# Third PSUM bank for the row-maximum scores, and a rearranged Vector engine start-up

A Trainium2 kernel in raw Bass, reviewed for correctness before it was run.

## The reference

~~~python
import numpy as np
import jax
import jax.numpy as jnp
def _softmax(x, axis=-1):
    return jax.nn.softmax(x, axis=axis)
def _gelu(x):
    return jax.nn.gelu(x, approximate=True)
def _silu(x):
    return jax.nn.silu(x)
def _sigmoid(x):
    return jax.nn.sigmoid(x)
def _layernorm(x, axis=-1, eps=1e-05):
    m = jnp.mean(x, axis=axis, keepdims=True)
    v = jnp.var(x, axis=axis, keepdims=True)
    return (x - m) / jnp.sqrt(v + eps)
def _scatter_add(tgt, idx, src, axis=0):
    return tgt.at[idx].add(src)
def _segment_sum(src, seg, n):
    return jax.ops.segment_sum(src, seg, n)
kernel_name = 'mk_seq_preln_d1_jaxref_r8_27d99e'
def setup_inputs(seed: int=0):
    np.random.seed(seed)
    _w = jnp.asarray
    def _L0_attn_setup():
        import jax, jax.numpy as jnp
        import numpy as np
        HIDDEN = 128
        HEADS = 16
        HEAD = HIDDEN // HEADS
        def _ternary_weight(key, shape):
            g = jax.random.normal(key, shape, dtype=jnp.float32)
            return jnp.where(jnp.abs(g) < 0.6, 0.0, jnp.sign(g)).astype(jnp.float32)
        def _tlin(x, w, s, b):
            return jnp.einsum('bsh,oh->bso', x, w) * s + b
        key = jax.random.key(seed)
        ks = jax.random.split(key, 10)
        x = jax.random.normal(ks[0], (2, 256, HIDDEN), dtype=jnp.float32)
        d = {'x': x}
        names = ['q', 'k', 'v', 'o']
        for i, n in enumerate(names):
            d[f'w_{n}'] = _ternary_weight(ks[1 + i], (HIDDEN, HIDDEN))
            d[f's_{n}'] = jnp.float32(0.02)
            d[f'b_{n}'] = jax.random.normal(ks[5 + i], (HIDDEN,), dtype=jnp.float32) * 0.02
        return d
    _L0_attn_in = _L0_attn_setup()
    def _L0_ffn_setup():
        import jax, jax.numpy as jnp
        import numpy as np
        NUM_TRUE = 8
        NUM_NULL = 2
        NUM_EXPERTS = NUM_TRUE + NUM_NULL
        TOP_K = 2
        key = jax.random.key(seed)
        k0, k1, k2 = jax.random.split(key, 3)
        B, S, D = (4, 256, 128)
        inputs = jax.random.normal(k0, (B, S, D), dtype=jnp.float32)
        gate_w = jax.random.normal(k1, (NUM_EXPERTS, D), dtype=jnp.float32) * 0.02
        gate_b = jnp.zeros((NUM_EXPERTS,), dtype=jnp.float32)
        expert_w = jax.random.normal(k2, (NUM_TRUE, D, D), dtype=jnp.float32) * 0.02
        expert_b = jnp.zeros((NUM_TRUE, D), dtype=jnp.float32)
        return {'inputs': inputs, 'gate_w': gate_w, 'gate_b': gate_b, 'expert_w': expert_w, 'expert_b': expert_b}
    _L0_ffn_in = _L0_ffn_setup()
    _d = {'L0_attn_x': _L0_attn_in['x'], 'L0_attn_w_q': _L0_attn_in['w_q'], 'L0_attn_s_q': _L0_attn_in['s_q'], 'L0_attn_b_q': _L0_attn_in['b_q'], 'L0_attn_w_k': _L0_attn_in['w_k'], 'L0_attn_s_k': _L0_attn_in['s_k'], 'L0_attn_b_k': _L0_attn_in['b_k'], 'L0_attn_w_v': _L0_attn_in['w_v'], 'L0_attn_s_v': _L0_attn_in['s_v'], 'L0_attn_b_v': _L0_attn_in['b_v'], 'L0_attn_w_o': _L0_attn_in['w_o'], 'L0_attn_s_o': _L0_attn_in['s_o'], 'L0_attn_b_o': _L0_attn_in['b_o'], 'L0_ffn_gate_w': _L0_ffn_in['gate_w'], 'L0_ffn_gate_b': _L0_ffn_in['gate_b'], 'L0_ffn_expert_w': _L0_ffn_in['expert_w'], 'L0_ffn_expert_b': _L0_ffn_in['expert_b']}
    _x0 = _d['L0_attn_x']
    _d['L0_attn_x'] = jax.random.normal(jax.random.fold_in(jax.random.key(seed), 1), (8, 512, 128), dtype=_x0.dtype)
    del _x0
    return _d
def reference(L0_attn_x, L0_attn_w_q, L0_attn_s_q, L0_attn_b_q, L0_attn_w_k, L0_attn_s_k, L0_attn_b_k, L0_attn_w_v, L0_attn_s_v, L0_attn_b_v, L0_attn_w_o, L0_attn_s_o, L0_attn_b_o, L0_ffn_gate_w, L0_ffn_gate_b, L0_ffn_expert_w, L0_ffn_expert_b):
    def _L0_attn_ref(x, w_q, s_q, b_q, w_k, s_k, b_k, w_v, s_v, b_v, w_o, s_o, b_o):
        import jax, jax.numpy as jnp
        import numpy as np
        HIDDEN = 128
        HEADS = 16
        HEAD = HIDDEN // HEADS
        def _ternary_weight(key, shape):
            g = jax.random.normal(key, shape, dtype=jnp.float32)
            return jnp.where(jnp.abs(g) < 0.6, 0.0, jnp.sign(g)).astype(jnp.float32)
        def _tlin(x, w, s, b):
            return jnp.einsum('bsh,oh->bso', x, w) * s + b
        B, S, H = x.shape
        def split_heads(t):
            return t.reshape(B, S, HEADS, HEAD).transpose(0, 2, 1, 3)
        q = split_heads(_tlin(x, w_q, s_q, b_q))
        k = split_heads(_tlin(x, w_k, s_k, b_k))
        v = split_heads(_tlin(x, w_v, s_v, b_v))
        scores = jnp.einsum('bhqd,bhkd->bhqk', q, k) / jnp.sqrt(jnp.float32(HEAD))
        attn = jax.nn.softmax(scores, axis=-1)
        ctx = jnp.einsum('bhqk,bhkd->bhqd', attn, v)
        ctx = ctx.transpose(0, 2, 1, 3).reshape(B, S, H)
        return _tlin(ctx, w_o, s_o, b_o)
    def _L0_ffn_ref(inputs, gate_w, gate_b, expert_w, expert_b):
        import jax, jax.numpy as jnp
        import numpy as np
        NUM_TRUE = 8
        NUM_NULL = 2
        NUM_EXPERTS = NUM_TRUE + NUM_NULL
        TOP_K = 2
        D = inputs.shape[-1]
        x = inputs.reshape(-1, D)
        gate_logits = x @ gate_w.T + gate_b
        gate_probs = jax.nn.softmax(gate_logits, axis=-1)
        weights, selected = jax.lax.top_k(gate_probs, TOP_K)
        true_mask = selected < NUM_TRUE
        true_weights = weights * true_mask
        denom = true_weights.sum(axis=-1, keepdims=True)
        denom = jnp.where(denom > 0, denom, jnp.ones_like(denom))
        norm_w = (true_weights / denom).astype(x.dtype)
        one_hot = jax.nn.one_hot(selected, NUM_EXPERTS, dtype=norm_w.dtype)
        combine_w = jnp.einsum('tk,tke->te', norm_w, one_hot)[:, :NUM_TRUE]
        expert_out = jnp.einsum('td,edh->teh', x, expert_w) + expert_b[None, :, :]
        out = jnp.einsum('te,teh->th', combine_w, expert_out)
        return out.reshape(inputs.shape[:-1] + (out.shape[-1],))
    x = L0_attn_x
    x = x + _L0_attn_ref(_layernorm(x, axis=-1), L0_attn_w_q, L0_attn_s_q, L0_attn_b_q, L0_attn_w_k, L0_attn_s_k, L0_attn_b_k, L0_attn_w_v, L0_attn_s_v, L0_attn_b_v, L0_attn_w_o, L0_attn_s_o, L0_attn_b_o)
    x = x + _L0_ffn_ref(_layernorm(x, axis=-1), L0_ffn_gate_w, L0_ffn_gate_b, L0_ffn_expert_w, L0_ffn_expert_b)
    return x
_drawn_inputs = setup_inputs
def setup_inputs(seed=0):
    import zlib
    import numpy as np
    out = dict(_drawn_inputs(seed))
    spreads = {'L0_ffn_gate_b': (0.0, 0.1), 'L0_ffn_expert_b': (0.0, 0.1)}
    factors = {'L0_attn_w_q': 8.0,
     'L0_attn_b_q': 8.0,
     'L0_attn_w_k': 8.0,
     'L0_attn_b_k': 8.0,
     'L0_attn_w_v': 7.414,
     'L0_attn_b_v': 8.0,
     'L0_attn_w_o': 6.257}
    for name, (base, spread) in spreads.items():
        noise = np.random.default_rng([zlib.crc32(name.encode()), seed]).standard_normal(out[name].shape)
        drawn = base * np.exp(spread * noise) if base else spread * noise
        out[name] = jnp.asarray(drawn.astype(out[name].dtype))
    for name, factor in factors.items():
        out[name] = (out[name] * factor).astype(out[name].dtype)
    return out
~~~

## The kernel before

This version passed the check below.

~~~python
from contextlib import ExitStack
import numpy as np
import concourse.bass as bass
from concourse import mybir
F32 = mybir.dt.float32
BF16 = mybir.dt.bfloat16
ALU = mybir.AluOpType
ACT = mybir.ActivationFunctionType
AX_X = mybir.AxisListType.X
P = 128
EPS = 1e-5
HEADS, HD = 16, 8
TOPW = 10
NE = 8
ROWS_QK = 6 * HD
ROW_MAX = P - 3
SLOTS = 64
GATE_STEPS = 22
W_DMAS = 5
POOL_SETUP_EB = 10
DVE_SETUP = 2
LOADS = 12
BF16_ONES = float(np.array([0x3F803F80], np.uint32).view(np.float32)[0])
Q_TERMS = (0, 0, 0, 1, 1, 2)
K_TERMS = (0, 1, 2, 0, 1, 0)
TASKS = (
    (5, "rows1", "A"), (7, "xn_t", "F"), (8, "ctx3", "T"), (9, "q", "F"), (11, "k", "F"),
    (13, "ctx_t", "T"), (14, "v", "F"), (16, "proj", "T"), (21, "rows2", "A"), (23, "ctx0", "A"),
    (28, "xn2_t", "T"), (31, "logits", "T"), (37, "rows3", "A"), (39, "ctx1", "A"),
    (43, "e0a", "T"), (45, "e0b", "T"), (47, "e1a", "T"), (49, "e1b", "T"), (51, "e2a", "T"),
    (52, "e2b", "T"), (54, "rows0", "F"), (56, "ctx2", "A"), (58, "e3a", "T"), (60, "e3b", "T"),
)
DESK = {name: n % 2 for n, (_, name, _) in enumerate(TASKS)}
PE_SLOT = {slot: name for slot, name, _ in TASKS}
WHO = {name: who for _, name, who in TASKS}
W_QK, W_V, W_O, W_GATE, W_END = 0, 2 * P, 3 * P, 4 * P, 4 * P + TOPW
V_BV, V_BO, V_BG, V_SCALES, V_END = 0, 4 * P, 5 * P, 5 * P + TOPW, 5 * P + TOPW + 4
def build(nc, x, weights, experts, vectors, qk_biases, expert_b, out):
    B, S, D = x.shape
    QT = S // P
    assert D == P and S == 512 and HEADS * HD == D and experts.shape[1] == NE * D
    def present(b):
        return {"A": 0 <= b < B, "F": b + 1 < B, "T": b >= 1}
    def uses(b, desk):
        return sum(present(b)[who] for _, name, who in TASKS if DESK[name] == desk)
    def place(b, name, inner):
        desk = DESK[name]
        first = 1 if inner else b
        here = present(first)
        n = sum(uses(bb, desk) for bb in range(-1, first))
        for _, other, who in TASKS:
            if other == name:
                break
            n += here[who] and DESK[other] == desk
        return n + (b - 1) * uses(1, desk) if inner else n
    ctx = ExitStack()
    with ctx:
        def sb(name, shape, dt=F32):
            return ctx.enter_context(nc.sbuf_tensor(name, shape, dt))
        def ps(name):
            return ctx.enter_context(nc.psum_tensor(name, [P, 512], F32))
        def sem(name):
            return ctx.enter_context(nc.semaphore(name))
        st_bank = [ps(f"st_bank{i}") for i in range(2)]
        s_bank = [ps(f"s_bank{i}") for i in range(2)]
        pv_bank = ps("pv_bank")
        desk_bank = [ps(f"desk_bank{i}") for i in range(2)]
        identity = sb("identity", [P, P])
        identity_bf = sb("identity_bf", [P, P], BF16)
        w_all = sb("w_all", [P, W_END])
        w_qk_t = w_all[:, W_QK:W_V].rearrange("i (n o) -> i n o", n=2)
        w_v_t = w_all[:, W_V:W_O]
        w_o_t = w_all[:, W_O:W_GATE]
        gate_t = w_all[:, W_GATE:W_END]
        w_exp = sb("w_exp", [P, NE * P])
        vec_all = sb("vec_all", [P, V_END])
        b_v_all = vec_all[:, V_BV:V_BO]
        b_o_all = vec_all[:, V_BO:V_BG]
        gate_b_all = vec_all[:, V_BG:V_SCALES]
        scales = vec_all[:, V_SCALES:V_END]
        eb_rows = sb("eb_rows", [3, NE * P], BF16)
        ones3 = sb("ones3", [3, P], BF16)
        qk_scale = sb("qk_scale", [P, 2])
        qk_bias_nat = sb("qk_bias_nat", [P, 2])
        qk_bias = sb("qk_bias", [P, 2])
        neg_half = sb("neg_half", [P, QT])
        zeros = sb("zeros", [P, QT, 4])
        order = sb("order", [P, QT, TOPW])
        x_all = sb("x_all", [P, B * QT, P])
        stats = sb("stats", [P, QT, 6])
        mean_var = sb("mean_var", [P, QT, 2])
        var_eps = sb("var_eps", [P, QT])
        rstd = sb("rstd", [P, QT])
        x_centred = sb("x_centred", [P, QT, P])
        xn = sb("xn", [P, QT, P])
        xn_t = sb("xn_t", [P, S])
        qk_full = sb("qk_full", [P, 2, S])
        qk_rest = sb("qk_rest", [P, 2, S])
        qk_parts = sb("qk_parts", [P, 2, 3, S], BF16)
        q_rows = [sb(f"q_rows{i}", [P, HEADS, S], BF16) for i in range(2)]
        k_rows = [sb(f"k_rows{i}", [P, HEADS, S], BF16) for i in range(2)]
        v_ones = [sb(f"v_ones{i}", [P, QT, HEADS, 32]) for i in range(2)]
        neg_max = sb("neg_max", [P, 2, QT, 4])
        neg_rest = sb("neg_rest", [P, QT, 4])
        max_parts = sb("max_parts", [P, 2, QT, 12], BF16)
        max_rows = sb("max_rows", [12, 2, S], BF16)
        probs = sb("probs", [P, 8, S])
        ctx_raw = sb("ctx_raw", [P, 2, S])
        inv_sum = sb("inv_sum", [P, QT, 4])
        ctx_tok = sb("ctx_tok", [P, QT, P])
        ctx_t = sb("ctx_t", [P, S])
        x_bias = sb("x_bias", [P, QT, P])
        x1 = sb("x1", [P, QT, P])
        stats2 = sb("stats2", [P, QT, 6])
        mean_var2 = sb("mean_var2", [P, QT, 2])
        var_eps2 = sb("var_eps2", [P, QT])
        rstd2 = sb("rstd2", [P, QT])
        x1_centred = sb("x1_centred", [P, QT, P])
        xn2 = sb("xn2", [P, QT, P])
        xn2_t = sb("xn2_t", [P, S])
        logits = sb("logits", [P, QT, TOPW])
        g4 = sb("g4", [P, 10, QT])
        g10 = sb("g10", [P, 10, QT, TOPW])
        true_w = sb("true_w", [P, QT, NE])
        chosen = sb("chosen", [P, QT, NE])
        combine_w = sb("combine_w", [P, QT, NE])
        prod = sb("prod", [P, 2, NE, P])
        eb_row = prod[0:1, 0, :, :].rearrange("p e d -> p (e d)")
        eb_rest = prod[0:1, 1, :, :].rearrange("p e d -> p (e d)")
        eb_parts = sb("eb_parts", [1, 3, NE * P], BF16)
        sum4 = sb("sum4", [P, 4, P])
        sum2 = sb("sum2", [P, 2, P])
        sum1 = sb("sum1", [P, P])
        y = sb("y", [P, QT, P])
        w_loaded = sem("w_loaded")
        x0_loaded = sem("x0_loaded")
        x_loaded = sem("x_loaded")
        pool_setup = sem("pool_setup")
        dve_setup = sem("dve_setup")
        eb_loaded = sem("eb_loaded")
        rows_cleared = sem("rows_cleared")
        filled = [sem("desk0_filled"), sem("desk1_filled")]
        emptied = [sem("desk0_emptied"), sem("desk1_emptied")]
        ln1 = sem("ln1")
        ln1_centred = sem("ln1_centred")
        xn_ready = sem("xn_ready")
        qk_split = sem("qk_split")
        rows_qk = sem("rows_qk")
        s_filled = sem("s_filled")
        max_done = sem("max_done")
        max_split = sem("max_split")
        rows_max = sem("rows_max")
        st_filled = sem("st_filled")
        exp_done = sem("exp_done")
        pv_done = sem("pv_done")
        pv_taken = sem("pv_taken")
        inv_done = sem("inv_done")
        xb_ready = sem("xb_ready")
        x1_ready = sem("x1_ready")
        ln2 = sem("ln2")
        ln2_centred = sem("ln2_centred")
        xn2_ready = sem("xn2_ready")
        gate = sem("gate")
        gate_exp = sem("gate_exp")
        mixed = sem("mixed")
        y_free = sem("y_free")
        block = ctx.enter_context(nc.Block())
        def wait(eng, semaphore, count):
            if not (isinstance(count, int) and count <= 0):
                eng.wait_ge(semaphore, count)
        def wait_filled(eng, b, name, inner):
            wait(eng, filled[DESK[name]], place(b, name, inner) + 1)
        def wait_emptied(eng, b, name, inner):
            wait(eng, emptied[DESK[name]], place(b, name, inner) + 1)
        def bodies(eng, body):
            body(-1, 1, False)
            body(0, 0, False)
            with eng.Fori(1, B - 2, 2) as b:
                body(b, 1, True)
                body(b + 1, 0, True)
            body(B - 1, 1, False)
            body(B, 0, False)
        def clear_rows(eng, par):
            eng.memset(q_rows[par][:, :, :].bitcast(F32), 0.0).then_inc(rows_cleared, 1)
            eng.memset(k_rows[par][:, :, :].bitcast(F32), BF16_ONES).then_inc(rows_cleared, 1)
        def parts_of(b, inner):
            return (True, True, True) if inner else tuple(present(b)[w] for w in "AFT")
        @block.sync
        def _(sync):
            x_v = x.rearrange("b (p t) d -> p b (t d)", p=P)
            out_v = out.rearrange("b (p t) d -> p b (t d)", p=P)
            sync.dma_start(x_all[:, 0:QT, :], x_v[:, 0, :]).then_inc(x0_loaded, 16)
            sync.dma_start(w_all[:, :], weights).then_inc(w_loaded, 16)
            sync.dma_start(vec_all[:, :], vectors.partition_broadcast(P)).then_inc(w_loaded, 16)
            sync.dma_start(qk_bias_nat[:, :], qk_biases).then_inc(w_loaded, 16)
            sync.dma_start(eb_row, expert_b.rearrange("(a e) h -> a (e h)", a=1)).then_inc(w_loaded, 16)
            sync.dma_start(w_exp[:, :], experts).then_inc(w_loaded, 16)
            for b in range(1, B):
                sync.dma_start(x_all[:, b * QT:(b + 1) * QT, :], x_v[:, b, :]).then_inc(x_loaded, 16)
            sync.wait_ge(pool_setup, POOL_SETUP_EB)
            sync.dma_start(eb_rows[:, :], eb_parts[:, :, :]).then_inc(eb_loaded, 16)
            def put_max_rows(b, g, par, inner):
                name = f"rows{g}"
                wait_emptied(sync, b - (g == 0), name, inner)
                sync.dma_start(q_rows[par][ROW_MAX:P, 4 * g:4 * g + 4, :], max_rows[:, g % 2, :]).then_inc(rows_max, 16)
            def body(b, par, inner):
                A, F, T = parts_of(b, inner)
                if A:
                    put_max_rows(b, 1, par, inner)
                if F:
                    wait(sync, st_filled, SLOTS * b)
                    if not inner:
                        wait(sync, rows_cleared, 2 * (b + 2) if b < 1 else 4)
                    for n, (rows, terms) in enumerate(((q_rows[1 - par], Q_TERMS), (k_rows[1 - par], K_TERMS))):
                        wait(sync, qk_split, 6 * (b + 1) + 3 * n + 3)
                        for t, part in enumerate(terms):
                            sync.dma_start(rows[HD * t:HD * t + HD, :, :], qk_parts[:, n, part, :]).then_inc(rows_qk, 16)
                if A:
                    put_max_rows(b, 2, par, inner)
                    put_max_rows(b, 3, par, inner)
                if F:
                    put_max_rows(b + 1, 0, 1 - par, inner)
                if T:
                    wait(sync, mixed, 1 + 16 * b)
                    sync.dma_start(out_v[:, bass.ds(b - 1, 1), :], y[:, :, :].rearrange("p (a t) d -> p a (t d)", a=1))\
                        .then_inc(y_free, 16)
            bodies(sync, body)
            sync.wait_ge(y_free, 16 * (B + 1))
        @block.gpsimd
        def _(pool):
            pool.memset(identity[:, :], 0.0).then_inc(pool_setup, 1)
            pool.wait_ge(pool_setup, 1)
            pool.affine_select(out=identity[:, :], in_=identity[:, :], compare_op=ALU.not_equal, fill=1.0,
                               base=0, pattern=[[-1, P]], channel_multiplier=1).then_inc(pool_setup, 1)
            pool.wait_ge(pool_setup, 2)
            pool.tensor_copy(identity_bf[:, :], identity[:, :]).then_inc(pool_setup, 1)
            pool.wait_ge(w_loaded, W_DMAS * 16)
            pool.tensor_copy(eb_parts[:, 0, :], eb_row).then_inc(pool_setup, 1)
            pool.wait_ge(pool_setup, 4)
            pool.tensor_tensor(eb_parts[:, 1, :], eb_row, eb_parts[:, 0, :], ALU.subtract)\
                .then_inc(pool_setup, 1)
            pool.tensor_tensor(eb_rest, eb_row, eb_parts[:, 0, :], ALU.subtract)\
                .then_inc(pool_setup, 1)
            pool.wait_ge(pool_setup, 6)
            pool.tensor_tensor(eb_parts[:, 2, :], eb_rest, eb_parts[:, 1, :], ALU.subtract)\
                .then_inc(pool_setup, 1)
            pool.memset(ones3[:, :], 1.0).then_inc(pool_setup, 1)
            for n in range(TOPW):
                last = pool.memset(order[:, :, n:n + 1], float(TOPW - n))
            last.then_inc(pool_setup, 1)
            pool.wait_ge(pool_setup, 9)
            pool.memset(zeros[:, :, :], 0.0)
            pool.memset(neg_half[:, :], -0.5).then_inc(pool_setup, 1)
            pool.wait_ge(pool_setup, 10)
            def split_max(b, g):
                n = 4 * b + g
                r = g % 2
                whole = neg_max[:, r, :, :]
                def part(k):
                    return max_parts[:, r, :, 4 * k:4 * k + 4]
                wait(pool, max_done, 16 * (n + 1))
                pool.tensor_tensor(part(0), whole, zeros[:, :, :], ALU.add).then_inc(max_split, 1)
                pool.wait_ge(max_split, 4 * n + 1)
                pool.tensor_tensor(part(1), whole, part(0), ALU.subtract).then_inc(max_split, 1)
                pool.tensor_tensor(neg_rest[:, :, :], whole, part(0), ALU.subtract).then_inc(max_split, 1)
                pool.wait_ge(max_split, 4 * n + 3)
                pool.tensor_tensor(part(2), neg_rest[:, :, :], part(1), ALU.subtract).then_inc(max_split, 1)
            def per_token(v):
                return v.unsqueeze(2).to_broadcast([P, QT, P])
            def mix(b, t):
                n = 1 + 16 * (b - 1) + 4 * t
                if t == 0:
                    wait(pool, y_free, 16 * b)
                pool.tensor_tensor(sum4[:, :, :], prod[:, t % 2, 0:4, :], prod[:, t % 2, 4:8, :], ALU.add).then_inc(mixed, 1)
                pool.wait_ge(mixed, n + 1)
                pool.tensor_tensor(sum2[:, :, :], sum4[:, 0:2, :], sum4[:, 2:4, :], ALU.add).then_inc(mixed, 1)
                pool.wait_ge(mixed, n + 2)
                pool.tensor_tensor(sum1[:, :], sum2[:, 0, :], sum2[:, 1, :], ALU.add).then_inc(mixed, 1)
                pool.wait_ge(mixed, n + 3)
                pool.tensor_tensor(y[:, t, :], sum1[:, :], x1[:, t, :], ALU.add).then_inc(mixed, 1)
            def body(b, par, inner):
                A, F, T = parts_of(b, inner)
                if not inner and b == 0:
                    pool.wait_ge(x_loaded, 16 * (B - 1))
                if A:
                    split_max(b, 1)
                if F:
                    wait(pool, ln1, 3 * (b + 1) + 2)
                    pool.tensor_tensor(x_centred[:, :, :], x_all[:, bass.ts(b + 1, QT), :],
                                       per_token(mean_var[:, :, 0]), ALU.subtract).then_inc(ln1_centred, 1)
                    wait(pool, ln1, 3 * (b + 1) + 3)
                    pool.tensor_tensor(rstd[:, :], var_eps[:, :], neg_half[:, :], ALU.pow).then_inc(ln1_centred, 1)
                    wait(pool, ln1_centred, 2 * (b + 2))
                    pool.tensor_tensor(xn[:, :, :], x_centred[:, :, :], per_token(rstd[:, :]), ALU.mult)\
                        .then_inc(xn_ready, 1)
                if T:
                    pool.tensor_tensor(x_bias[:, :, :], x_all[:, bass.ts(b - 1, QT), :],
                                       b_o_all.unsqueeze(1).to_broadcast([P, QT, P]), ALU.add)\
                        .then_inc(xb_ready, 1)
                if F:
                    for n, name in enumerate("qk"):
                        c = 6 * (b + 1) + 3 * n
                        wait_emptied(pool, b, name, inner)
                        pool.tensor_tensor(qk_parts[:, n, 1, :], qk_full[:, n, :], qk_parts[:, n, 0, :],
                                           ALU.subtract).then_inc(qk_split, 1)
                        pool.tensor_tensor(qk_rest[:, n, :], qk_full[:, n, :], qk_parts[:, n, 0, :],
                                           ALU.subtract).then_inc(qk_split, 1)
                        pool.wait_ge(qk_split, c + 2)
                        pool.tensor_tensor(qk_parts[:, n, 2, :], qk_rest[:, n, :], qk_parts[:, n, 1, :],
                                           ALU.subtract).then_inc(qk_split, 1)
                if not inner and b == -1:
                    clear_rows(pool, 1)
                if A:
                    split_max(b, 2)
                if T:
                    wait(pool, ln2, 3 * (b - 1) + 2)
                    pool.tensor_tensor(x1_centred[:, :, :], x1[:, :, :],
                                       per_token(mean_var2[:, :, 0]), ALU.subtract).then_inc(ln2_centred, 1)
                    wait(pool, ln2, 3 * (b - 1) + 3)
                    pool.tensor_tensor(rstd2[:, :], var_eps2[:, :], neg_half[:, :], ALU.pow).then_inc(ln2_centred, 1)
                    wait(pool, ln2_centred, 2 * b)
                    pool.tensor_tensor(xn2[:, :, :], x1_centred[:, :, :], per_token(rstd2[:, :]), ALU.mult)\
                        .then_inc(xn2_ready, 1)
                if A:
                    split_max(b, 3)
                for t in range(QT):
                    if T:
                        wait_emptied(pool, b, f"e{t}b", inner)
                        mix(b, t)
                    if F and t == 0:
                        split_max(b + 1, 0)
            pool.memset(sum1[:, :], 0.0).then_inc(mixed, 1)
            pool.memset(y[:, :, :], 0.0).then_inc(y_free, 16)
            pool.wait_ge(x0_loaded, 16)
            bodies(pool, body)
        @block.scalar
        def _(act):
            def take_pv(b, g):
                n = 4 * b + g
                wait(act, pv_done, 4 * n + 4)
                act.copy(ctx_raw[:, g % 2, :], pv_bank[:, :]).then_inc(pv_taken, 1)
            def take_rows(b, name, inner):
                g = int(name[-1])
                wait_filled(act, b, name, inner)
                act.copy(max_rows[:, g % 2, :], desk_bank[DESK[name]][0:12, 0:S // 2].bitcast(BF16))\
                    .then_inc(emptied[DESK[name]], 1)
            def take(b, name, dst, inner):
                wait_filled(act, b, name, inner)
                act.copy(dst[:, :], desk_bank[DESK[name]][:, :]).then_inc(emptied[DESK[name]], 1)
            def body(b, par, inner):
                A, F, T = parts_of(b, inner)
                for s in range(SLOTS):
                    if A:
                        a = SLOTS * b + s
                        wait(act, st_filled, a + 1)
                        if s % 4 == 0:
                            wait(act, pv_done, 16 * b + s // 4 - 1)
                        act.activation(probs[:, s % 8, :], st_bank[s % 2][:, :], ACT.Exp).then_inc(exp_done, 1)
                    if s == 5 and T:
                        take_pv(b - 1, 3)
                    if s == 6 and A:
                        take_rows(b, "rows1", inner)
                    if s == 8 and F:
                        take(b, "xn_t", xn_t, inner)
                    if s in (10, 12) and F:
                        n, name = (0, "q") if s == 10 else (1, "k")
                        bank = desk_bank[DESK[name]]
                        wait_filled(act, b, name, inner)
                        act.activation(qk_parts[:, n, 0, :], bank[:, :], ACT.Identity,
                                       scale=qk_scale[:, n:n + 1], bias=qk_bias[:, n:n + 1])
                        act.activation(qk_full[:, n, :], bank[:, :], ACT.Identity,
                                       scale=qk_scale[:, n:n + 1], bias=qk_bias[:, n:n + 1])\
                            .then_inc(emptied[DESK[name]], 1)
                    if s == 14 and T:
                        take(b, "ctx_t", ctx_t, inner)
                    if s == 21 and A:
                        take_pv(b, 0)
                    if s == 22 and A:
                        take_rows(b, "rows2", inner)
                    if s == 29 and T:
                        take(b, "xn2_t", xn2_t, inner)
                    if s == 35 and T:
                        wait(act, gate, GATE_STEPS * (b - 1) + 2)
                        act.activation(g10[:, 1, :, :], g10[:, 0, :, :], ACT.Exp).then_inc(gate_exp, 1)
                    if s == 37 and A:
                        take_pv(b, 1)
                    if s == 38 and A:
                        take_rows(b, "rows3", inner)
                    if s == 53 and A:
                        take_pv(b, 2)
                    if s == 55 and F:
                        take_rows(b, "rows0", inner)
            act.wait_ge(dve_setup, DVE_SETUP)
            bodies(act, body)
        @block.vector
        def _(dve):
            for i in range(2):
                nc.vector.memset(v_ones[i][:, :, :, HD + 1:32], 0.0)
                last = nc.vector.memset(v_ones[i][:, :, :, HD:HD + 1], 1.0)
            last.then_inc(dve_setup, 1)
            clear_rows(nc.vector, 0)
            dve.wait_ge(w_loaded, W_DMAS * 16)
            root = float(1.0 / np.sqrt(np.float32(HD)))
            nc.vector.tensor_scalar(qk_scale[:, 0:1], scales[:, 0:1], root, None, ALU.mult)
            nc.vector.tensor_copy(qk_scale[:, 1:2], scales[:, 1:2])
            nc.vector.tensor_scalar(qk_bias[:, 0:1], qk_bias_nat[:, 0:1], root, None, ALU.mult)
            nc.vector.tensor_copy(qk_bias[:, 1:2], qk_bias_nat[:, 1:2]).then_inc(dve_setup, 1)
            dve.wait_ge(pool_setup, POOL_SETUP_EB)
            dve.wait_ge(x0_loaded, 16)
            def norm_ctx(b, g, body_b, inner):
                n, name = 4 * b + g, f"ctx{g}"
                wait_filled(dve, body_b, name, inner)
                bank = desk_bank[DESK[name]][:, :].rearrange("p (t c k) -> p t c k", t=QT, k=32)
                nc.vector.reciprocal(inv_sum[:, :, :], bank[:, :, :, HD]).then_inc(inv_done, 1)
                wait(dve, inv_done, n + 1)
                nc.vector.tensor_tensor(
                    ctx_tok[:, :, 32 * g:32 * g + 32].rearrange("p t (c d) -> p t c d", d=HD),
                    bank[:, :, :, 0:HD], inv_sum[:, :, :].unsqueeze(3).to_broadcast([P, QT, 4, HD]),
                    ALU.mult).then_inc(emptied[DESK[name]], 1)
            def weigh(b, t, half, inner):
                name = f"e{t}{'ab'[half]}"
                wait_filled(dve, b, name, inner)
                if t >= 2 and half == 0:
                    wait(dve, mixed, 1 + 16 * (b - 1) + 4 * (t - 1))
                nc.vector.tensor_tensor(
                    prod[:, t % 2, 4 * half:4 * half + 4, :],
                    desk_bank[DESK[name]][:, :].rearrange("p (e d) -> p e d", e=4),
                    combine_w[:, t, 4 * half:4 * half + 4].unsqueeze(2).to_broadcast([P, 4, P]),
                    ALU.mult).then_inc(emptied[DESK[name]], 1)
            WEIGH = {46: (0, 0), 47: (0, 1), 49: (1, 0), 51: (1, 1), 53: (2, 0), 54: (2, 1), 60: (3, 0), 62: (3, 1)}
            def body(b, par, inner):
                A, F, T = parts_of(b, inner)
                def step(n, instruction):
                    instruction.then_inc(gate, 1)
                def after(n):
                    wait(dve, gate, GATE_STEPS * (b - 1) + n)
                def wide(v):
                    return v.unsqueeze(2).to_broadcast([P, QT, TOPW])
                V = nc.vector
                if not inner and b == 0:
                    dve.wait_ge(x_loaded, 16 * (B - 1))
                for s in range(SLOTS):
                    if s == 1 and F:
                        wait(dve, ln1, 3 * (b + 1) + 1)
                    if s == 20 and T:
                        wait(dve, ln2, 3 * (b - 1) + 1)
                    if (A if s < 32 else F):
                        u = SLOTS * b + s + 32
                        g, t, c = (s // 16 + 2) % 4, s % 16 // 4, s % 4
                        wait(dve, s_filled, u + 1)
                        V.reduce_max(neg_max[:, g % 2, t, c:c + 1], s_bank[s % 2][:, :], AX_X,
                                     negate=True).then_inc(max_done, 1)
                    if s == 0 and F:
                        for t in range(QT):
                            last = V.bn_stats(stats[:, t, :], x_all[:, bass.ts((b + 1) * QT + t, 1), :]
                                              .rearrange("p a d -> p (a d)"))
                        last.then_inc(ln1, 1)
                    if s == 1 and F:
                        for t in range(QT):
                            last = V.bn_aggr(mean_var[:, t, :], stats[:, t, :])
                        last.then_inc(ln1, 1)
                    if s == 2 and F:
                        wait(dve, ln1, 3 * (b + 1) + 2)
                        V.tensor_scalar(var_eps[:, :], mean_var[:, :, 1], EPS, None, ALU.add).then_inc(ln1, 1)
                    if s == 10 and T:
                        norm_ctx(b - 1, 3, b, inner)
                    if s == 15 and F:
                        wait_filled(dve, b, "v", inner)
                        V.scalar_tensor_tensor(
                            out=v_ones[1 - par][:, :, :, 0:HD].rearrange("p t h d -> p (t h) d"),
                            in0=desk_bank[DESK["v"]][:, :].rearrange("p (a d) -> p a d", d=HD),
                            scalar=scales[:, 2:3], in1=b_v_all.rearrange("p (a d) -> p a d", d=HD),
                            op0=ALU.mult, op1=ALU.add).then_inc(emptied[DESK["v"]], 1)
                    if s == 18 and T:
                        wait_filled(dve, b, "proj", inner)
                        wait(dve, xb_ready, b)
                        wait(dve, mixed, 1 + 16 * (b - 1))
                        V.scalar_tensor_tensor(
                            out=x1[:, :, :].rearrange("p t d -> p (t d)"), in0=desk_bank[DESK["proj"]][:, :],
                            scalar=scales[:, 3:4], in1=x_bias[:, :, :].rearrange("p t d -> p (t d)"),
                            op0=ALU.mult, op1=ALU.add).then_inc(emptied[DESK["proj"]], 1)
                    if s == 19 and T:
                        wait_emptied(dve, b, "proj", inner)
                        for t in range(QT):
                            last = V.bn_stats(stats2[:, t, :], x1[:, t, :])
                        last.then_inc(ln2, 1)
                    if s == 20 and T:
                        for t in range(QT):
                            last = V.bn_aggr(mean_var2[:, t, :], stats2[:, t, :])
                        last.then_inc(ln2, 1)
                    if s == 21 and T:
                        wait(dve, ln2, 3 * (b - 1) + 2)
                        V.tensor_scalar(var_eps2[:, :], mean_var2[:, :, 1], EPS, None, ALU.add).then_inc(ln2, 1)
                    if s == 25 and A:
                        norm_ctx(b, 0, b, inner)
                    if s == 32 and T:
                        wait_filled(dve, b, "logits", inner)
                        V.tensor_tensor(logits[:, :, :],
                                        desk_bank[DESK["logits"]][:, 0:QT * TOPW].rearrange("p (t e) -> p t e", e=TOPW),
                                        gate_b_all.unsqueeze(1).to_broadcast([P, QT, TOPW]),
                                        ALU.add).then_inc(emptied[DESK["logits"]], 1)
                    if s == 33 and T:
                        wait_emptied(dve, b, "logits", inner)
                        step(1, V.reduce_max(g4[:, 0, :], logits[:, :, :], AX_X, negate=True))
                        after(1)
                        step(2, V.tensor_tensor(g10[:, 0, :, :], logits[:, :, :], wide(g4[:, 0, :]), ALU.add))
                    if s == 37 and T:
                        wait(dve, gate_exp, b)
                        step(3, V.reduce_sum(g4[:, 1, :], g10[:, 1, :, :], AX_X))
                        after(3)
                        step(4, V.reciprocal(g4[:, 2, :], g4[:, 1, :]))
                    if s == 38 and T:
                        after(4)
                        step(5, V.tensor_tensor(g10[:, 2, :, :], g10[:, 1, :, :], wide(g4[:, 2, :]), ALU.mult))
                        after(5)
                        step(6, V.reduce_max(g4[:, 3, :], g10[:, 2, :, :], AX_X))
                    if s == 39 and T:
                        after(6)
                        step(7, V.tensor_tensor(g10[:, 3, :, :], g10[:, 2, :, :], wide(g4[:, 3, :]), ALU.subtract))
                        after(7)
                        step(8, V.scalar_tensor_tensor(out=g10[:, 4, :, :], in0=g10[:, 3, :, :], scalar=0.0,
                                                       in1=order[:, :, :], op0=ALU.is_ge, op1=ALU.mult))
                    if s == 40 and T:
                        after(8)
                        step(9, V.reduce_max(g4[:, 4, :], g10[:, 4, :, :], AX_X))
                        after(9)
                        step(10, V.tensor_tensor(g10[:, 5, :, :], g10[:, 4, :, :], wide(g4[:, 4, :]), ALU.is_equal))
                    if s == 41 and T:
                        after(10)
                        step(11, V.scalar_tensor_tensor(out=g10[:, 6, :, :], in0=g10[:, 5, :, :], scalar=-2.0,
                                                        in1=g10[:, 2, :, :], op0=ALU.mult, op1=ALU.add))
                        after(11)
                        step(12, V.reduce_max(g4[:, 5, :], g10[:, 6, :, :], AX_X))
                    if s == 41 and A:
                        norm_ctx(b, 1, b, inner)
                    if s == 42 and T:
                        after(12)
                        step(13, V.tensor_tensor(g10[:, 7, :, :], g10[:, 6, :, :], wide(g4[:, 5, :]), ALU.subtract))
                        after(13)
                        step(14, V.scalar_tensor_tensor(out=g10[:, 8, :, :], in0=g10[:, 7, :, :], scalar=0.0,
                                                        in1=order[:, :, :], op0=ALU.is_ge, op1=ALU.mult))
                    if s == 43 and T:
                        after(14)
                        step(15, V.reduce_max(g4[:, 6, :], g10[:, 8, :, :], AX_X))
                        after(15)
                        step(16, V.tensor_tensor(g10[:, 9, :, :], g10[:, 8, :, :], wide(g4[:, 6, :]), ALU.is_equal))
                        after(16)
                        step(17, V.tensor_tensor(chosen[:, :, :], g10[:, 5, :, 0:NE], g10[:, 9, :, 0:NE], ALU.add))
                    if s == 44 and T:
                        after(17)
                        step(18, V.tensor_tensor(true_w[:, :, :], g10[:, 2, :, 0:NE], chosen[:, :, :], ALU.mult))
                        after(18)
                        step(19, V.reduce_sum(g4[:, 7, :], true_w[:, :, :], AX_X))
                        after(19)
                        step(20, V.scalar_tensor_tensor(out=g4[:, 8, :], in0=g4[:, 7, :], scalar=0.0,
                                                        in1=g4[:, 7, :], op0=ALU.is_le, op1=ALU.add))
                    if s == 45 and T:
                        after(20)
                        step(21, V.reciprocal(g4[:, 9, :], g4[:, 8, :]))
                        after(21)
                        step(22, V.tensor_tensor(combine_w[:, :, :], true_w[:, :, :],
                                                 g4[:, 9, :].unsqueeze(2).to_broadcast([P, QT, NE]), ALU.mult))
                    if s == 46 and T:
                        after(22)
                    if s in WEIGH and T:
                        weigh(b, *WEIGH[s], inner)
                    if s == 58 and A:
                        norm_ctx(b, 2, b, inner)
            bodies(dve, body)
        @block.tensor
        def _(pe):
            T_ = nc.tensor
            pe.wait_ge(pool_setup, POOL_SETUP_EB)
            pe.wait_ge(w_loaded, W_DMAS * 16)
            pe.wait_ge(dve_setup, DVE_SETUP)
            pe.wait_ge(eb_loaded, 16)
            def scores_t(b, s, par):
                g, t, c = s // 16, s % 16 // 4, s % 4
                if s % 16 == 0:
                    wait(pe, rows_max, 16 * (4 * b + g + 1))
                wait(pe, exp_done, SLOTS * b + s - 1)
                T_.matmul(st_bank[s % 2][:, :], k_rows[par][:, 4 * g + c, P * t:P * t + P], q_rows[par][:, 4 * g + c, :],
                          start=True, stop=True).then_inc(st_filled, 1)
            def scores(b, s, par):
                u = SLOTS * b + s + 32
                g, t, c = (s // 16 + 2) % 4, s % 16 // 4, s % 4
                if s == 32:
                    wait(pe, rows_qk, 16 * LOADS * (b + 2))
                wait(pe, max_done, u - 1)
                T_.matmul(s_bank[s % 2][:, :], q_rows[par][0:ROW_MAX, 4 * g + c, P * t:P * t + P],
                          k_rows[par][0:ROW_MAX, 4 * g + c, :],
                          start=True, stop=True).then_inc(s_filled, 1)
            def values(b, n, par):
                g, t = n // 4, n % 4
                wait(pe, exp_done, SLOTS * b + 4 * n + 4)
                if t == 0:
                    wait(pe, pv_taken, 4 * b + g)
                for c in range(4):
                    last = T_.matmul(pv_bank[32 * c:32 * c + 32, :], v_ones[par][:, t, 4 * g + c, :],
                                     probs[:, 4 * (n % 2) + c, :], start=t == 0, stop=t == QT - 1)
                last.then_inc(pv_done, 1)
            def task(b, name, par, inner):
                desk, bank = DESK[name], desk_bank[DESK[name]]
                wait(pe, emptied[desk], place(b, name, inner))
                if name.startswith("rows"):
                    g = int(name[-1])
                    n = 4 * (b + (g == 0)) + g
                    wait(pe, max_split, 4 * n + 4)
                    rows = bank[0:12, 0:S // 2].bitcast(BF16)
                    for t in range(QT):
                        last = T_.transpose(rows[:, P * t:P * t + P], max_parts[:, g % 2, t, :], identity_bf[:, :])
                elif name == "xn_t":
                    wait(pe, xn_ready, b + 2)
                    for t in range(QT):
                        last = T_.transpose(bank[:, P * t:P * t + P], xn[:, t, :], identity[:, :])
                elif name in "qk":
                    wait_emptied(pe, b, "xn_t", inner)
                    last = T_.matmul(bank[:, :], w_qk_t[:, "qk".index(name), :], xn_t[:, :], start=True, stop=True)
                elif name == "v":
                    for t in range(QT):
                        last = T_.matmul(bank[:, P * t:P * t + P], xn_t[:, P * t:P * t + P], w_v_t,
                                         start=True, stop=True)
                elif name in ("ctx0", "ctx1", "ctx2", "ctx3"):
                    g = int(name[-1])
                    wait(pe, pv_taken, 4 * (b - (g == 3)) + g + 1)
                    for t in range(QT):
                        last = T_.transpose(bank[:, P * t:P * t + P], ctx_raw[:, g % 2, P * t:P * t + P],
                                            identity[:, :])
                elif name == "ctx_t":
                    wait_emptied(pe, b, "ctx3", inner)
                    for t in range(QT):
                        last = T_.transpose(bank[:, P * t:P * t + P], ctx_tok[:, t, :], identity[:, :])
                elif name == "proj":
                    wait_emptied(pe, b, "ctx_t", inner)
                    for t in range(QT):
                        last = T_.matmul(bank[:, P * t:P * t + P], ctx_t[:, P * t:P * t + P], w_o_t,
                                         start=True, stop=True)
                elif name == "xn2_t":
                    wait(pe, xn2_ready, b)
                    for t in range(QT):
                        last = T_.transpose(bank[:, P * t:P * t + P], xn2[:, t, :], identity[:, :])
                elif name == "logits":
                    wait_emptied(pe, b, "xn2_t", inner)
                    for t in range(QT):
                        last = T_.matmul(bank[:, TOPW * t:TOPW * t + TOPW], xn2_t[:, P * t:P * t + P], gate_t,
                                         start=True, stop=True)
                else:
                    t, half = int(name[1]), "ab".index(name[2])
                    T_.matmul(bank[:, :], xn2_t[:, P * t:P * t + P],
                              w_exp[:, 512 * half:512 * half + 512], start=True, stop=False)
                    last = T_.matmul(bank[:, :], ones3[:, :], eb_rows[:, 512 * half:512 * half + 512],
                                     start=False, stop=True)
                last.then_inc(filled[desk], 1)
            def body(b, par, inner):
                here = dict(zip("AFT", parts_of(b, inner)))
                for s in range(SLOTS):
                    if here["A"]:
                        scores_t(b, s, par)
                    if s < 32 and here["A"]:
                        scores(b, s, par)
                    if s >= 32 and here["F"]:
                        scores(b, s, 1 - par)
                    if s % 4 == 3:
                        if s > 3 and here["A"]:
                            values(b, s // 4 - 1, par)
                        if s == 3 and here["T"]:
                            values(b - 1, 15, 1 - par)
                    if s in PE_SLOT and here[WHO[PE_SLOT[s]]]:
                        task(b, PE_SLOT[s], par, inner)
            bodies(pe, body)
def kernel(**inputs):
    import concourse.bacc as _bacc
    from concourse.bass_utils import run_bass_kernel_spmd as _run
    a = {name[3:]: np.asarray(v) for name, v in inputs.items()}
    qk_order = np.arange(P).reshape(HEADS, HD).T.ravel()
    weights = np.concatenate([a["attn_w_q"].T[:, qk_order], a["attn_w_k"].T[:, qk_order], a["attn_w_v"].T,
                              a["attn_w_o"].T, a["ffn_gate_w"].T], axis=1)
    scalars = [a[f"attn_s_{n}"].reshape(1) for n in "qkvo"]
    arrays = {
        "x": a["attn_x"],
        "weights": weights,
        "experts": a["ffn_expert_w"].transpose(1, 0, 2).reshape(P, NE * P),
        "vectors": np.concatenate([np.tile(a["attn_b_v"], 4), a["attn_b_o"], a["ffn_gate_b"]] + scalars),
        "qk_biases": np.stack([a["attn_b_q"][qk_order], a["attn_b_k"][qk_order]], axis=1),
        "expert_b": a["ffn_expert_b"],
    }
    arrays = {name: np.ascontiguousarray(v) for name, v in arrays.items()}
    nc = _bacc.Bacc("TRN2", target_bir_lowering=False, num_devices=1)
    args = [nc.dram_tensor(name, v.shape, mybir.dt.from_np(v.dtype), kind="ExternalInput").ap()
            for name, v in arrays.items()]
    args.append(nc.dram_tensor("layer_out", arrays["x"].shape, F32, kind="ExternalOutput").ap())
    build(nc, *args)
    return _run(nc, [arrays], core_ids=[0]).results[0]["layer_out"]
~~~

## The change

The change lets TensorE run two score matmuls ahead of the VectorE row maxima instead of one, by rotating through three PSUM banks and using the eighth and last bank. Because 64 slots are not a multiple of three, the first slot of each body waits for every earlier maximum. The start-up path is shortened as well: VectorE no longer waits for the Pool set-up, and it clears the first pair of row buffers only after issuing the first layer-norm statistics, so Pool can start normalising sooner.

~~~diff
--- before.py
+++ after.py
@@ -61,9 +61,9 @@
             return ctx.enter_context(nc.psum_tensor(name, [P, 512], F32))
         def sem(name):
             return ctx.enter_context(nc.semaphore(name))
         st_bank = [ps(f"st_bank{i}") for i in range(2)]
-        s_bank = [ps(f"s_bank{i}") for i in range(2)]
+        s_bank = [ps(f"s_bank{i}") for i in range(3)]
         pv_bank = ps("pv_bank")
         desk_bank = [ps(f"desk_bank{i}") for i in range(2)]
         identity = sb("identity", [P, P])
         identity_bf = sb("identity_bf", [P, P], BF16)
@@ -397,16 +397,14 @@
             for i in range(2):
                 nc.vector.memset(v_ones[i][:, :, :, HD + 1:32], 0.0)
                 last = nc.vector.memset(v_ones[i][:, :, :, HD:HD + 1], 1.0)
             last.then_inc(dve_setup, 1)
-            clear_rows(nc.vector, 0)
             dve.wait_ge(w_loaded, W_DMAS * 16)
             root = float(1.0 / np.sqrt(np.float32(HD)))
             nc.vector.tensor_scalar(qk_scale[:, 0:1], scales[:, 0:1], root, None, ALU.mult)
             nc.vector.tensor_copy(qk_scale[:, 1:2], scales[:, 1:2])
             nc.vector.tensor_scalar(qk_bias[:, 0:1], qk_bias_nat[:, 0:1], root, None, ALU.mult)
             nc.vector.tensor_copy(qk_bias[:, 1:2], qk_bias_nat[:, 1:2]).then_inc(dve_setup, 1)
-            dve.wait_ge(pool_setup, POOL_SETUP_EB)
             dve.wait_ge(x0_loaded, 16)
             def norm_ctx(b, g, body_b, inner):
                 n, name = 4 * b + g, f"ctx{g}"
                 wait_filled(dve, body_b, name, inner)
@@ -447,9 +445,9 @@
                     if (A if s < 32 else F):
                         u = SLOTS * b + s + 32
                         g, t, c = (s // 16 + 2) % 4, s % 16 // 4, s % 4
                         wait(dve, s_filled, u + 1)
-                        V.reduce_max(neg_max[:, g % 2, t, c:c + 1], s_bank[s % 2][:, :], AX_X,
+                        V.reduce_max(neg_max[:, g % 2, t, c:c + 1], s_bank[s % 3][:, :], AX_X,
                                      negate=True).then_inc(max_done, 1)
                     if s == 0 and F:
                         for t in range(QT):
                             last = V.bn_stats(stats[:, t, :], x_all[:, bass.ts((b + 1) * QT + t, 1), :]
@@ -461,8 +459,10 @@
                         last.then_inc(ln1, 1)
                     if s == 2 and F:
                         wait(dve, ln1, 3 * (b + 1) + 2)
                         V.tensor_scalar(var_eps[:, :], mean_var[:, :, 1], EPS, None, ALU.add).then_inc(ln1, 1)
+                    if s == 2 and not inner and b == -1:
+                        clear_rows(V, 0)
                     if s == 10 and T:
                         norm_ctx(b - 1, 3, b, inner)
                     if s == 15 and F:
                         wait_filled(dve, b, "v", inner)
@@ -585,10 +585,10 @@
                 u = SLOTS * b + s + 32
                 g, t, c = (s // 16 + 2) % 4, s % 16 // 4, s % 4
                 if s == 32:
                     wait(pe, rows_qk, 16 * LOADS * (b + 2))
-                wait(pe, max_done, u - 1)
-                T_.matmul(s_bank[s % 2][:, :], q_rows[par][0:ROW_MAX, 4 * g + c, P * t:P * t + P],
+                wait(pe, max_done, u if s == 0 else u - 2)
+                T_.matmul(s_bank[s % 3][:, :], q_rows[par][0:ROW_MAX, 4 * g + c, P * t:P * t + P],
                           k_rows[par][0:ROW_MAX, 4 * g + c, :],
                           start=True, stop=True).then_inc(s_filled, 1)
             def values(b, n, par):
                 g, t = n // 4, n % 4
~~~

## The check

The check is the build for the chip, then a run in the instruction-level simulator with its race detector on. The run must end, and the outputs must be finite and agree with the reference within bounds. The ways it can end:

A. it passes
B. a data race: two accesses to the same memory (SBUF, PSUM or DRAM) that nothing orders, a PSUM bank conflict among them
C. a semaphore race: a wait that different increments can meet, or an increment or clear that is not ordered with a wait and can change what the wait sees
D. deadlock or hang: instructions wait on each other for ever, whether the build finds the cycle, the simulator stops, or the run times out
E. NaN or inf turns up in an output or on the way
F. wrong values: finite, but they differ from the reference by more than the check allows
G. a read of memory that was never written or still holds another tile's data, or an access out of bounds
H. the build refuses the kernel: no space, an operand or instruction that the hardware rules do not allow, or a check of the builder such as low-precision accumulation
I. the chip stops the program with an error

## The review, before the run

**PSUM space.** The banks are `st_bank` 2, `s_bank` 3, `pv_bank` 1 and `desk_bank` 2. That is eight full 2 KiB banks, which fits exactly.

**`s_bank` rotation.** PE writes `s_bank[s % 3]`, and DVE reads it after `wait(dve, s_filled, u + 1)`. Both sides use the same index.
- Inside a body, the previous user of the bank is score u-3. `max_done >= u - 2` means maxima 0..u-3 are done, which is sufficient.
- Across bodies, s=63 and s=0 both use bank 0. At s=0 the wait is `u`, so all earlier maxima are done.
- At s=1 and s=2 the last users are s=61 and s=62. Both are score u-4, which is covered.
- In body -1, s=32 gives u=0. The first three waits are non-positive and are skipped, over banks 2, 0, 1. Then u=3 reuses bank 2 with wait 1. This is safe.

**Deadlock at the stricter s=0 wait.** DVE needs slot 63 of the previous body. Its inputs from PE up to there (`e3b` at PE slot 60, `ctx2` at slot 56, score 63) are all issued earlier. There is no cycle.

**`neg_max` reuse with PE further ahead.** Group n+2 overwrites group n. PE waits `max_split` in `rows0` at slot 54, `rows1` at 5, `rows2` at 21 and `rows3` at 37, each before the scores of group n+2. DVE still waits `s_filled`. This is safe.

**Dropped `dve.wait_ge(pool_setup, POOL_SETUP_EB)`.** DVE first reads `order` and writes `prod` in body 1, after `filled` from PE. PE itself waited on `pool_setup`. The early DVE writes (`stats`, `mean_var`, `var_eps`) touch nothing that Pool set-up uses. This is safe.

**`rows_cleared`.** This place deserves the least trust. Two engines increment it: DVE twice in `clear_rows(V, 0)` and Pool twice in `clear_rows(pool, 1)`. In body -1, sync waits for 2 (`2 * (b + 2)`) and then sends the DMAs into `q_rows[0]` and `k_rows[0]`. That wait must mean DVE's two increments, not Pool's.

In the old code it did. DVE cleared before its second `dve_setup` increment. PE and ACT waited for `DVE_SETUP`, and Pool's clear came after `wait_emptied` for `q` and `k`, both produced by PE and ACT. Pool's increments were therefore always the third and fourth.

The clear now follows `V.tensor_scalar(var_eps...)`, whose `ln1` increment is the last DVE event Pool needs before its own clear. Pool waits `ln1 >= 3`, makes `xn`, then waits on ACT for `q` and `k`, splits both and clears. The next DVE signal after the clear is `emptied` for `v`, which Pool does not wait for there.

Nothing orders the two pairs of increments. If Pool were early, or each engine had done one memset, sync would pass at 2 while DVE still had to clear buffer 0. The memset would then overlap the DMA or wipe its rows.

Estimated timing hides this. DVE's two memsets cover 4096 fp32 columns each, about 4.3 µs apiece. Pool must first go through normalise, transpose, two projections and six 512-column operations. Values are thus likely right in a run, but a detector that follows ordering rather than time should reject the wait. Since the wait in fact collects DVE's clocks, the report should name the semaphore before the data.

The b=0 wait for 4 needs all four increments and is unambiguous.

**Uninitialised reads.** The constant rows of buffer 0 reach PE through `rows_cleared`, then the DMAs, then `rows_qk`. They are written in the expected timing.

**Shapes and numerics.** Matmul shapes, dtypes and arithmetic are unchanged. `b == -1` is tested only after `not inner`, so no register value is compared.

Chances: A 20%, B 8%, C 66%, D 2%, E 1%, F 1%, G 1%, H 1%, I 0%.

Forecast: C

## The result

The version failed with a semaphore race.

~~~text
SemaphoreRace: Pool (I-283) increments semaphore 106:rows_cleared from 2 to 3 and is not ordered after SP (I-68)'s wait for it >= 2, which can be met by DVE (I-2010) (incremented it to 1), DVE (I-2011) (incremented it to 2) and also by DVE (I-2010) (incremented it to 1) and this update: on hardware the wait may pass after either.
~~~

## The repair

A later version passed the same check. Against the failing version:

~~~diff
--- before.py
+++ after.py
@@ -138,7 +138,7 @@
         pool_setup = sem("pool_setup")
         dve_setup = sem("dve_setup")
         eb_loaded = sem("eb_loaded")
-        rows_cleared = sem("rows_cleared")
+        rows_cleared = [sem(f"rows_cleared{i}") for i in range(2)]
         filled = [sem("desk0_filled"), sem("desk1_filled")]
         emptied = [sem("desk0_emptied"), sem("desk1_emptied")]
         ln1 = sem("ln1")
@@ -181,8 +181,8 @@
             body(B - 1, 1, False)
             body(B, 0, False)
         def clear_rows(eng, par):
-            eng.memset(q_rows[par][:, :, :].bitcast(F32), 0.0).then_inc(rows_cleared, 1)
-            eng.memset(k_rows[par][:, :, :].bitcast(F32), BF16_ONES).then_inc(rows_cleared, 1)
+            eng.memset(q_rows[par][:, :, :].bitcast(F32), 0.0).then_inc(rows_cleared[par], 1)
+            eng.memset(k_rows[par][:, :, :].bitcast(F32), BF16_ONES).then_inc(rows_cleared[par], 1)
         def parts_of(b, inner):
             return (True, True, True) if inner else tuple(present(b)[w] for w in "AFT")
         @block.sync
@@ -210,7 +210,7 @@
                 if F:
                     wait(sync, st_filled, SLOTS * b)
                     if not inner:
-                        wait(sync, rows_cleared, 2 * (b + 2) if b < 1 else 4)
+                        wait(sync, rows_cleared[1 - par], 2)
                     for n, (rows, terms) in enumerate(((q_rows[1 - par], Q_TERMS), (k_rows[1 - par], K_TERMS))):
                         wait(sync, qk_split, 6 * (b + 1) + 3 * n + 3)
                         for t, part in enumerate(terms):
@@ -436,6 +436,7 @@
                     return v.unsqueeze(2).to_broadcast([P, QT, TOPW])
                 V = nc.vector
                 if not inner and b == 0:
+                    dve.wait_ge(pool_setup, POOL_SETUP_EB)
                     dve.wait_ge(x_loaded, 16 * (B - 1))
                 for s in range(SLOTS):
                     if s == 1 and F:
~~~

## Which parts matter

Each of these was run through the same check:

- only the part of the repair at lines 439 to 439 (from `dve.wait_ge(x_loaded, 16 * (B - 1))`) of the failing version: failed with a semaphore race, as before
- the repair without its part at lines 439 to 439 (from `dve.wait_ge(x_loaded, 16 * (B - 1))`) of the failing version: passed the check

## Why

**The lines.** `rows_cleared` had two producers. `clear_rows` adds 1 after each of its two memsets. DVE clears buffer 0 and Pool clears buffer 1, so four increments land on one semaphore. In body -1 SP executes `wait(sync, rows_cleared, 2 * (b + 2) if b < 1 else 4)`, which is a wait for 2. It then sends DMAs into `q_rows[0]` and `k_rows[0]`, so the 2 has to mean DVE's two memsets.

**Why the old code was unambiguous.** DVE ran `clear_rows(nc.vector, 0)` before the instruction that raises `dve_setup` to 2. ACT and PE both wait for `DVE_SETUP`. Pool's `clear_rows(pool, 1)` follows `wait_emptied` for `q` and `k`, which need PE's matmuls and ACT's copies. DVE's increments therefore always came first, and Pool's were the third and fourth.

**What the change broke.** `clear_rows(V, 0)` now stands after `V.tensor_scalar(var_eps[:, :], ...).then_inc(ln1, 1)` at slot 2 of body -1. That `ln1` increment is the last DVE event on Pool's path to its own clear:
- Pool waits `ln1` >= 3 and makes `xn`.
- PE and ACT carry `xn_t`, `q` and `k`.
- Pool waits `emptied` for `q` and `k` (desk 1 at 2, desk 0 at 1). Both are raised by ACT.
- Pool splits `q` and `k`, then clears.

DVE's next signal is the `emptied` for `v`, the second on desk 0, and Pool does not wait for it there. Nothing orders Pool's memsets after DVE's.

**How the message follows.** In the simulated order DVE raised the count to 1 and then 2, and Pool raised it from 2 to 3. Pool's first increment does not wait for DVE's second. The value 2 can therefore also be reached by one DVE memset and one Pool memset. That is the alternative the tool prints: "also by DVE (I-2010) (incremented it to 1) and this update". In that case SP could send rows into `k_rows[0]` while DVE's fill with `BF16_ONES` was still unfinished.

**What the repair does.** It makes `rows_cleared` a list of two semaphores, increments `rows_cleared[par]` in `clear_rows`, and has SP wait `wait(sync, rows_cleared[1 - par], 2)`.
- Body -1 has `par` 1, so SP waits on semaphore 0, which only DVE increments.
- Body 0 has `par` 0, so SP waits on semaphore 1, which only Pool increments.

Each semaphore has one producer and a total of 2, so the wait can be met only when both memsets of that buffer are done. This cures the fault; it does not merely silence the check. The waits on DVE's memsets before the DMAs are now real.

**What does not matter.** The added `dve.wait_ge(pool_setup, POOL_SETUP_EB)` at body 0 has nothing to do with it. Alone, it failed with a semaphore race as before, and the repair without it passed. The repaired version keeps the three-bank `s_bank` rotation with its waits, and the place of `clear_rows(V, 0)`. It passes, so neither needed changing for this check.

**What is not settled.** The three semaphore edits (declaration, increments, wait) were not run apart; they only make sense together. Moving the clear back before the second `dve_setup` increment should also restore the order; not run. No run shows wrong data from the ambiguous wait.

## On a chip

It could do harm: the Trainium skill's architecture overview says that engines run in parallel and synchronise only through semaphores, so on a chip SP may pass at 2 with a DVE memset outstanding, and that memset could then wipe freshly loaded rows of buffer 0. By the code, Pool must first wait for a normalisation, a transpose, two projections and two splits, while DVE has only two memsets left, so the bad order looks unlikely. No chip run is shown.

## The review in hindsight

The forecast was right, and for the right reason. The deciding step was to ask what SP's 2 must stand for ("That wait must mean DVE's two increments, not Pool's") and then to find which signals put DVE's clear before Pool's, in the old code and in the new. The review located the old ordering in `dve_setup`. It saw that the last DVE event on Pool's path, the `ln1` increment of `var_eps`, now comes before the clear, and that the `emptied` of `v` is not awaited by Pool.

It also named the tool's exact alternative, "each engine had done one memset", and did not let the comfortable timing estimate decide.

Two of its clearances are borne out. It judged the removed `pool_setup` wait on DVE to be harmless, and the repair without that line passes. It counted the three-bank rotation as safe, including the stricter wait at s=0, and the repaired version keeps that unchanged. No real flaw shows.

## What to carry to other kernels

When an instruction that increments a semaphore is moved, list every other engine that increments the same semaphore, and check that each wait can still be met only by the increments it stands for. An order may rest on an unrelated semaphore raised later on the same engine, as `dve_setup` did here, and moving the work past that signal removes it. In this kernel a semaphore per buffer, each raised by one compute engine, made the wait for 2 unambiguous; DMA increments need a separate check, because transfers in flight together can fill one count between them.
